# A change to a kernel

A Trainium2 kernel in raw Bass. Each change is traced through the code before it is run; then its result is given, and at the end why.

## The inputs

From the reference program:

~~~python
kernel_name = 'mk_decoder_postln_d1_seqx_r4_0fdf3f'
~~~

The reference program's inputs, by name, type and shape:

~~~text
x: float32 [8, 512, 256]
ctx_512: float32 [8, 1024, 128]
L0_attn_W_qkv: float32 [256, 3072]
L0_attn_RF: float32 [16, 64, 64]
L0_attn_W_out: float32 [1024, 256]
L0_attn_b_out: float32 [256]
L0_xattn_Wk: float32 [256, 256]
L0_xattn_bk: float32 [256]
L0_xattn_Wq: float32 [256, 256]
L0_xattn_bq: float32 [256]
L0_xattn_Wv: float32 [256, 256]
L0_xattn_bv: float32 [256]
L0_xattn_Wck: float32 [128, 256]
L0_xattn_bck: float32 [256]
L0_xattn_Wcq: float32 [256, 256]
L0_xattn_bcq: float32 [256]
L0_xattn_Wcv: float32 [128, 256]
L0_xattn_bcv: float32 [256]
L0_xattn_Wp: float32 [256, 256]
L0_xattn_bp: float32 [256]
L0_ffn_gate_w: float32 [8, 256]
L0_ffn_gate_b: float32 [8]
L0_ffn_w1: float32 [8, 1024, 256]
L0_ffn_b1: float32 [8, 1024]
L0_ffn_w2: float32 [8, 256, 1024]
L0_ffn_b2: float32 [8, 256]
~~~

## The kernel

This version passes the check below. Parts that the changes do not touch are left out, as marked.

~~~python
import numpy as np
import concourse.bass as bass
from concourse import mybir
from contextlib import ExitStack
F32 = mybir.dt.float32
F32R = mybir.dt.float32r
BF16 = mybir.dt.bfloat16
I32 = mybir.dt.int32
U32 = mybir.dt.uint32
ALU = mybir.AluOpType
ACT = mybir.ActivationFunctionType
AX = mybir.AxisListType
P = 128
B, T, C = 8, 512, 256
NT = T // P
KC = C // P
LH, LD = 16, 64
LR = LH * LD
NPAIR = LH // 2
QUAD = 32
NQ = P // QUAD
XH, XD = 16, 16
TC_, CC = 1024, 128
NTC = TC_ // P
E, HID = 8, 1024
NHC = HID // P
LN_EPS = 1e-5
STAB = 1e-6
SCALE = float(1.0 / np.sqrt(XD))
NEG = -1e30
LOWEST = -3.0e38
ROWS = 2 * XD
MAXROW = 1
MCOLS = 2 * 2 * NT
ZW = 32
HG = 2
HP = P // HG
VW = XD + 1
RW = XD + 1
JOBS = [
    ("g0", "A", 0, ("rank",)), ("ksum", "D", 1, ("kf2",)), ("norm", "D", 2, ("gate",)), ("g1", "A", 3, ("kf3",)),
    ("bc0", "D", 0, ("g0",)), ("bc1", "D", 1, ("ksum",)), ("kc0", "A", 2, ("norm",)), ("kv", "A", 3, ("g1",)),
    ("bc2", "D", 0, ("bc0",)), ("bc3", "D", 1, ("bc1",)), ("m0", "A", 2, ("kc0",)), ("m1", "A", 3, ("kv",)),
    ("attn0", "D", 0, ("bc2",)), ("attn1", "D", 1, ("bc3",)), ("vc0", "A", 2, ("m0",)), ("vc1", "A", 3, ("m1",)),
    ("kc1", "A", 0, ("attn0",)), ("x1a", "A", 1, ("attn1",)), ("x1b", "D", 1, ("attn1",)), ("qc0", "D", 2, ("vc0",)), ("q0", "A", 3, ("vc1",)),
    ("k0", "D", 0, ("kc1",)), ("v", "A", 2, ("qc0",)), ("qc1", "A", 3, ("q0",)), ("q1", "A", 3, ("q0",)),
    ("k1", "A", 2, ("v",)), ("qf0", "A", 3, ("qc1", "q1")), ("qf1", "A", 2, ("k1",)),
    ("qf2", "A", 2, ()), ("yT", "A", 3, ()), ("proj0", "D", 0, ()), ("proj1", "D", 0, ()), ("qf3", "A", 1, ()),
    ("kf0", "A", 2, ("qf2",)), ("kf1", "A", 3, ("yT",)), ("x2T", "A", 0, ("proj0", "proj1")), ("gate", "D", 2, ("kf0",)),
    ("kf2", "A", 1, ("qf3",)), ("rank", "D", 0, ("x2T",)), ("kf3", "A", 3, ("kf1",))]
NQF = 4
NJ = len(JOBS)
JN = {name: n for n, (name, _, _, _) in enumerate(JOBS)}
WHO = {name: who for name, who, _, _ in JOBS}
SLOT = {name: slot for name, _, slot, _ in JOBS}
FORMER = {name: former for name, _, _, former in JOBS}
HALF = {"x1a": 0, "x1b": 1, "qc1": 0, "q1": 1, "proj0": 0, "proj1": 1}
ACT_AT = {name: sum(who == "A" for _, who, _, _ in JOBS[:n + 1]) for name, n in JN.items()}
DVE_AT = {name: sum(who == "D" for _, who, _, _ in JOBS[:n + 1]) for name, n in JN.items()}
N_ACT, N_DVE = ACT_AT["kf3"], DVE_AT["kf3"]
STAGED = ("kc0", "kc1", "qc0", "q0", "k0", "qc1", "q1", "k1")
HB = 2
PAIRS = XH // HB
SLOTS = 4
LEAD = SLOTS - 1
BANK = 512
LOAD = 2 * 16
LANDED = {p: 2 * LOAD * (p // SLOTS + 1) for p in range(PAIRS)}
EACH = 2 * LOAD * (PAIRS // SLOTS)
MAX_SELF = [[(3, 0)], [(2, 0), (0, 384)], [(1, 0)]]
EXP_SELF = [[(0, 0)], [(1, 0), (3, 384)], [(2, 0)]]
NSELF = len(EXP_SELF)
NU = NSELF + NTC
E_COLS = [512, 512, 256] + [BANK] * NTC
NMU = 2 * NT + len(MAX_SELF)
MBANKS = 3
MAXES = NMU * HB
ERING = 4
AHEAD = 10
ROW_AFTER = 4
FIRST_ROW = 2
BEHIND = 3
LATER = 2
SWAP = (0, 1)
def head_half(j, a):
    half = a ^ SWAP[j % 4 // 2]
    return slice(half * LD, (half + 1) * LD)
FIRST_PARTS = [("v", 1, 3), ("qc1", 0, 3), ("q1", 0, 3), ("k1", 0, 3),
               ("qf0", 0, 4), ("qf0", 1, 4), ("qf1", 0, 4), ("qf1", 1, 3)]
PARTS = {"v": 2, "qf0": 2, "qf1": 2, "qf2": 2, "qf3": 2, "kf2": 2}
def heads_order():
    maxima = []
    for p in range(PAIRS):
        maxima += [("max", p, m) for m in range(MAXES)]
    for p in range(PAIRS):
        at = maxima.index(("max", p, MAXES - 1)) + 1 + (FIRST_ROW if p == 0 else ROW_AFTER if p + 1 < PAIRS else 0)
        maxima.insert(at, ("row", p, 0))
    def take(count):
        taken = []
        while maxima and (count or maxima[0][0] == "row"):
            count -= maxima[0][0] == "max"
            taken.append(maxima.pop(0))
        return taken
    order = []
    for name, part, count in FIRST_PARTS:
        order += take(count)
        order.append(("part", name, part))
    order += take(MAXES + AHEAD - sum(count for _, _, count in FIRST_PARTS))
    turns, held = [], []
    steps = PAIRS * NU
    for k in range(steps + BEHIND):
        if k < steps:
            order.append(("exp", *divmod(k, NU)))
        order += take(HB)
        kept = order[-1][0] == "keep" or order[-1 - HB][0] == "keep" or order[-1 - HB - 1][0] == "keep"
        if k >= BEHIND:
            held.append(k - BEHIND)
        if held and held[0] % NU == 0 and held[0] and kept and k + 1 < steps + BEHIND:
            continue
        for m in held:
            order.append(("weigh", *divmod(m, NU)))
            if m % NU == 0 and turns:
                order.append(turns.pop())
            if m % NU == NU - 1:
                order.append(("keep", m // NU, 0))
                turns.append(("turn", m // NU, 0))
        held = []
    assert not maxima
    return order + [("part", "qf2", 0)] + turns + [("part", "qf2", 1)]
ORDER = heads_order()
def reciprocals_later():
    order = [e for e in ORDER if e[0] in ("max", "turn")]
    for p in range(PAIRS - 1):
        at = order.index(("turn", p, 0))
        order.insert(min(at + 1 + LATER, order.index(("turn", p + 1, 0))), order[at])
        del order[at]
    return order
DVE_ORDER = reciprocals_later()
RING = [e for e in ORDER if e[0] in ("max", "row", "turn")]
RING_AT = {e: n for n, e in enumerate(RING)}
NRING, NRED = len(RING), sum(e[0] == "max" for e in RING) + 1
LAST_TURN = ("turn", PAIRS - 1, 0)
RED_AT = {e: sum(f[0] == "max" or f == LAST_TURN for f in RING[:n + 1]) for n, e in enumerate(RING)}
NEXP = PAIRS * NU
TILE = 128
TH = TILE // P
NTILE = (B * T + E * (TILE - 1)) // TILE
assert NTILE % 2 == 1
MORE = T // TILE
CR = C + 1
E_STEPS = 30
NOBODY = float(1 << 20)
BLANKS = 3
GROUP = 512 // TILE
assert NTILE * TILE >= B * T + E * (TILE - 1) - (TILE - 1)
def decoder(nc, x, xT, ctxT, wqkT, wv_l, rf, w_out, b_out, wk, bk, wq, bq, wv, bv, wck, bck, wcq, bcq,
            wcv, bcv, wp, bp, gate_wT, gate_b, w1T, b1p, w2T, b2, ident_d, mask_qk, mask_kq, sel_d, fold_d,
            tri_d, iota_d, number_d, out, nb=B):
    xs = nc.dram_tensor("xs", [NTILE, TILE, CR], F32, kind="Internal").ap()
    ctx = ExitStack()
    with ctx:
        ident = ctx.enter_context(nc.sbuf_tensor("ident", [P, P], F32))
        eid = ctx.enter_context(nc.sbuf_tensor("eid", [P, NTILE], I32))
        s_moved = ctx.enter_context(nc.semaphore("s_moved"))
        s_w2 = ctx.enter_context(nc.semaphore("s_w2"))
        s_w = [ctx.enter_context(nc.semaphore(f"s_w{i}")) for i in range(2)]
        b1s = [ctx.enter_context(nc.sbuf_tensor(f"b1s{i}", [P, NHC], F32)) for i in range(2)]
        with nc.sbuf_tensor("w2s", [P, E * NHC * C], F32) as w2s, \
                nc.sbuf_tensor("w1s0", [P, KC, HID], F32) as w1s0, nc.sbuf_tensor("w1s1", [P, KC, HID], F32) as w1s1:
            pass
        w1s = [w1s0, w1s1]
        attentions(nc, x, xT, ctxT, wqkT, wv_l, rf, w_out, b_out, wk, bk, wq, bq, wv, bv, wck, bck,
                   wcq, bcq, wcv, bcv, wp, bp, gate_wT, gate_b, w2T, ident_d, mask_qk, mask_kq, sel_d, fold_d,
                   tri_d, iota_d, number_d, ident, eid, w2s, w1s, b1s, w1T, b1p, s_moved, s_w2, s_w, xs, nb)
        experts(nc, ident, eid, w2s, w1s, b1s, s_moved, s_w2, s_w, xs, w1T, b1p, b2, out)
def attentions(nc, x, xT, ctxT, wqkT, wv_l, rf, w_out, b_out, wk, bk, wq, bq, wv, bv, wck, bck,
               wcq, bcq, wcv, bcv, wp, bp, gate_wT, gate_b, w2T, ident_d, mask_qk, mask_kq, sel_d, fold_d,
               tri_d, iota_d, number_d, ident, eid, w2s, w1s, b1s, w1T, b1p, s_moved, s_w2, s_w, xs, nb):
    ctx = ExitStack()
    with ctx:
        def sb(name, shape, dt=F32):
            return ctx.enter_context(nc.sbuf_tensor(name, shape, dt))
        def sem(name):
            return ctx.enter_context(nc.semaphore(name))
        hk = [sb(f"hk{i}", [P, T + TC_]) for i in range(SLOTS)]
        hq = [sb(f"hq{i}", [P, 2 * T]) for i in range(SLOTS)]
        va = sb("va", [P, NT, XH, VW])
        mrow = [sb(f"mrow{i}", [MCOLS, P]) for i in range(2)]
        mpad = [sb(f"mpad{i}", [P, MCOLS]) for i in range(2)]
        zt = sb("zt", [P, 2 * NT * HB, VW])
        wq_s = sb("wq_s", [P, KC, C])
        wk_s = sb("wk_s", [P, KC, C])
        wcq_s = sb("wcq_s", [P, KC, C])
        wv_s = sb("wv_s", [P, KC, C])
        with nc.sbuf_tensor("den", [P, T], F32) as den, nc.sbuf_tensor("rhi", [P, T], F32R) as rhi, \
                nc.sbuf_tensor("rT", [P, T], F32R) as rT, nc.sbuf_tensor("ahead_c", [P, 912], F32), \
                nc.sbuf_tensor("big_c", [P, 4 * LR], F32) as big_c:
            pass
        es = sb("es", [P, ERING, HB * BANK])
        vca = sb("vca", [P, NTC, XH, VW])
        sb("behind_c", [P, 272])
        big_a = sb("big_a", [P, NPAIR * T])
        with nc.sbuf_tensor("big_b", [P, NT * LR], F32) as big_b:
            pass
        stage = {"kc": sb("stage_kc", [P, KC, TC_]), "qc": sb("stage_qc", [P, KC, T]),
                 "q": sb("stage_q", [P, KC, T]), "k": sb("stage_k", [P, KC, T])}
        causal = sb("causal", [P, NT * P], BF16)
        sel = sb("sel", [P, NPAIR, P], F32R)
        lowrow = sb("lowrow", [P, 1])
        rowno = sb("rowno", [P, 1], I32)
        rowin = sb("rowin", [P, 1], I32)
        onescol = sb("onescol", [P, 1])
        wqf = sb("wqf", [P, KC, LR])
        wkf = sb("wkf", [P, KC, LR])
        wvl = sb("wvl", [P, KC, LR])
        wo = sb("wo", [P, NPAIR, C])
        wp_s = sb("wp_s", [P, KC, C])
        wck_s = sb("wck_s", [P, C])
        wcv_s = sb("wcv_s", [P, C])
        gw_s = sb("gw_s", [P, KC, E])
        bias_c = sb("bias_c", [P, 4, KC])
        bo_bc = sb("bo_bc", [P, C])
        bp_bc = sb("bp_bc", [P, C])
        bv_c = sb("bv_c", [P, 2, KC])
        gb_bc = sb("gb_bc", [P, E])
        rank8 = sb("rank8", [P, E])
        x_s = sb("x_s", [P, NT, C])
        xT_s = sb("xT_s", [P, KC, T])
        ctxT_s = sb("ctxT_s", [P, TC_])
        phiq = big_a[:].rearrange("p (j t) -> p j t", j=NPAIR)
        phik = big_b[:].rearrange("p (i r) -> p i r", i=NT)
        rfbd = big_a[:, 0:NPAIR * P].rearrange("p (j r) -> p j r", j=NPAIR)
        wqkT_s = big_b[:].rearrange("p (j c) -> p j c", j=2 * NPAIR)
        g_s = big_c[:, 0:KC * LR].rearrange("p (k r) -> p k r", k=KC)
        m_s = big_c[:, KC * LR:KC * LR + NPAIR * C].rearrange("p (j c) -> p j c", j=NPAIR)
        sel_f = big_c[:, 0:NPAIR * P].rearrange("p (j r) -> p j r", j=NPAIR)
        kvh = sb("kvh", [P, NPAIR, LD])
        ksbd = sb("ksbd", [P, NPAIR * QUAD + 4])
        xb = sb("xb", [P, NT, C])
        r_s = sb("r_s", [P, NT, C])
        stats = sb("stats", [P, NT, 6])
        mv = sb("mv", [P, 4, NT])
        nwt = sb("nwt", [P, 5, NT])
        nwi = sb("nwi", [P, 2, NT], I32)
        x1 = sb("x1", [P, NT, CR])
        x1T = sb("x1T", [P, KC, T])
        craw = [sb(f"craw{i}", [P, NT, HB, 2]) for i in range(2)]
        zk = sb("zk", [P, 2, T // 2])
        rec = sb("rec", [P, 2 * NT * HB])
        yn = sb("yn", [P, 2 * NT * HB, XD])
        y_s = sb("y_s", [P, NT, C])
        psum01 = y_s[:].rearrange("p i c -> p (i c)")
        psum23 = r_s[:].rearrange("p i c -> p (i c)")
        yT_s = g_s[:, :, 0:T]
        lg = sb("lg", [P, NT, E])
        lmax = sb("lmax", [P, NT])
        lw = sb("lw", [P, NT, E])
        tri = sb("tri", [P, P], BF16)
        ones = sb("ones", [P, P], BF16)
        onehot = sb("onehot", [P, NT, E], BF16)
        iota = sb("iota", [P, B * NT])
        number = sb("number", [P, B * NT])
        upto = sb("upto", [P, NTILE])
        full_at = sb("full_at", [P, MORE])
        below = sb("below", [P, E + 1, E])
        ranked = sb("ranked", [P, (NT + 1) * E])
        place = sb("place", [P, E])
        room = sb("room", [P, E])
        over = sb("over", [P, E])
        more = sb("more", [P, E, MORE])
        fresh = sb("fresh", [P, E])
        prior = sb("prior", [P, E + 1, E])
        first = sb("first", [P, E + 1])
        used = sb("used", [P, 1])
        anew = sb("anew", [P, E])
        apart = sb("apart", [P, E])
        where = sb("where", [P, NT, E])
        slotf = sb("slotf", [P, NT])
        slot = sb("slot", [P, NT], U32)
        begun = kvh[:].rearrange("p j r -> p (j r)")[:, 0:NTILE * E].rearrange("p (t e) -> p t e", e=E)
        owner = sb("owner", [P, NTILE])
        newer = sb("newer", [P, NTILE])
        known = sb("known", [P, NTILE])
        ps = [ctx.enter_context(nc.psum_tensor(f"ps{i}", [P, 2 * BANK], F32)) for i in range(4)]
        eslot = [ps[2], ps[3]]
        mbank = [ps[0][:, 0:BANK], ps[0][:, BANK:2 * BANK], ps[1][:, 0:BANK]]
        zbank = ps[1][:, BANK:2 * BANK]
        s_const = sem("s_const")
        s_wqk = [sem(f"s_wqk{n}") for n in range(4)]
        s_zrf = sem("s_zrf")
        s_rf = sem("s_rf")
        s_sel = sem("s_sel")
        s_zsel = sem("s_zsel")
        s_rows = sem("s_rows")
        s_setup = sem("s_setup")
        s_wprod = sem("s_wprod")
        s_x = sem("s_x")
        s_ctx = sem("s_ctx")
        s_early = sem("s_early")
        s_minus = sem("s_minus")
        s_relu = sem("s_relu")
        s_fold = sem("s_fold")
        s_tile = sem("s_tile")
        s_act = sem("s_act")
        s_dve = sem("s_dve")
        s_dstep = sem("s_dstep")
        s_xb = sem("s_xb")
        s_ln = sem("s_ln")
        s_cross = [sem(f"s_cross{i}") for i in range(SLOTS)]
        s_self = [sem(f"s_self{i}") for i in range(SLOTS)]
        s_ring = sem("s_ring")
        s_red = sem("s_red")
        s_max = sem("s_max")
        s_turned = sem("s_turned")
        s_mrow = sem("s_mrow")
        s_sc = sem("s_sc")
        s_exp = sem("s_exp")
        s_av = sem("s_av")
        s_cut = sem("s_cut")
        s_vone = sem("s_vone")
        s_past = sem("s_past")
        s_psum = sem("s_psum")
        s_keep = sem("s_keep")
        s_zt = sem("s_zt")
        s_rec = sem("s_rec")
        s_yn = sem("s_yn")
        s_ys = sem("s_ys")
# ... lines 328 to 333 left out
        def sums_of():
            return yn[:].rearrange("p (w t a) d -> p w t (a d)", w=2, t=NT)
        def cur(b, per, k):
            return b * per + (per + k)
        block = ctx.enter_context(nc.Block())
        WJ = NPAIR // 2
        LOADS = 31
        SEL_DMA = 4 * NQ
        xs_flat = xs.rearrange("t r c -> (t r c)").rearrange("(p n) -> p n", p=P)
        blank = x1[:].rearrange("p i c -> p (i c)")[:, 0:BLANKS * CR]
        NZ = NTILE * TILE // (P * BLANKS)
        assert NZ * P * BLANKS == NTILE * TILE
        @block.sync
        def _(sp):
            def const(dst, src):
                sp.dma_start(dst, src).then_inc(s_const, 16)
# ... lines 350 to 358 left out
            def load_x(b):
                sp.dma_start(x_s[:], x[b].rearrange("(i p) c -> p i c", p=P)).then_inc(s_x, 16)
                sp.dma_start(xT_s[:], xT[b].rearrange("(k p) t -> p k t", p=P)).then_inc(s_x, 16)
            def load_context(b):
                sp.dma_start(ctxT_s[:], ctxT[b]).then_inc(s_ctx, 16)
# ... lines 364 to 382 left out
            for n, src in enumerate((bk, bck, bq, bcq)):
                sp.dma_start(bias_c[:, n, :], src.rearrange("(k p) -> p k", p=P),
                             allow_slow_non_contiguous=True).then_inc(s_const, 16)
            for n, src in enumerate((bv, bcv)):
                sp.dma_start(bv_c[:, n, :], src.rearrange("(k p) -> p k", p=P),
                             allow_slow_non_contiguous=True).then_inc(s_const, 16)
            for dst, src in ((bo_bc, b_out), (bp_bc, bp), (gb_bc, gate_b)):
                const(dst[:], src.rearrange("(a c) -> a c", a=1).broadcast_to([P, dst.shape[1]]))
# ... lines 391 to 399 left out
            def staged(b, *names):
                for name in names:
                    if WHO[name] == "A":
                        sp.wait_ge(s_act, cur(b, N_ACT, ACT_AT[name]))
                    else:
                        sp.wait_ge(s_dve, cur(b, N_DVE, DVE_AT[name]))
                    sp.sem_inc(s_pace, 1)
            def load(name, p, to, col, done):
                of, first = stage[name], p % (PAIRS // 2) * HB * XD
                w = of.shape[-1]
                for u in range(2):
                    sp.dma_start(to[p % SLOTS][u * HB * ROWS:(u + 1) * HB * ROWS:2, col:col + w],
                                 of[first:first + HB * XD, p // (PAIRS // 2), :]).then_inc(done[p % SLOTS], 16)
            def load_cross_keys(p):
                load("kc", p, hk, T, s_cross)
            def load_cross_queries(p):
                load("qc", p, hq, T, s_cross)
            def load_own_queries(p):
                load("q", p, hq, 0, s_self)
            def load_own_keys(p):
                load("k", p, hk, 0, s_self)
            def place_maxima(b, p):
                sp.wait_ge(s_turned, cur(b, PAIRS, p + 1))
                sp.sem_inc(s_pace, 1)
                for a in range(HB):
                    at = a * ROWS + MAXROW
                    sp.dma_start(hq[p % SLOTS][at:at + 1, :].rearrange("p (n c) -> p n c", c=P),
                                 mrow[p % 2][a * 2 * NT:(a + 1) * 2 * NT, :]).then_inc(s_mrow, 16)
            sp.wait_ge(s_minus, SLOTS)
            with sp.Fori(0, nb) as b:
# ... lines 430 to 449 left out
                for p in range(PAIRS):
                    place_maxima(b, p)
                    if 1 <= p < PAIRS - LEAD:
                        if p == 1:
                            staged(b, "kc1", "qc1", "q1", "k1")
                        sp.wait_ge(s_sc, cur(b, NEXP, p * NU))
                        sp.sem_inc(s_pace, 1)
                        load_cross_keys(p + LEAD)
# ... lines 458 to 472 left out
        def _(pool):
# ... lines 474 to 483 left out
            def first_sum():
                nc.gpsimd.tensor_tensor(psum01, phik[:, 0, :], phik[:, 1, :], ALU.add).then_inc(s_psum, 1)
# ... lines 486 to 488 left out
            with pool.Fori(0, nb) as b:
# ... lines 490 to 501 left out
                def cut(p, n):
                    k = p * NU + n
                    pool.wait_ge(s_exp, cur(b, NEXP, k + 1))
                    pool.sem_inc(s_past, 1)
                    for j, col in EXP_SELF[n]:
                        block = es[:, k % ERING, :].rearrange("p (a c) -> p a c", a=HB)[:, :, col:col + P]
                        last = nc.gpsimd.affine_select(block, block, [[0, HB], [1, P]], ALU.is_ge, 0.0, base=0,
                                                       channel_multiplier=-1)
                    last.then_inc(s_cut, 1)
                def results(p):
                    pool.wait_ge(s_rec, b * (PAIRS - 1) + (p + 1))
                    pool.sem_inc(s_past, 1)
                    nc.gpsimd.tensor_tensor(yn[:], zt[:, :, 0:XD], rec[:].unsqueeze(2).broadcast_to([P, 2 * NT * HB, XD]),
                                            ALU.mult).then_inc(s_yn, 1)
                    pool.wait_ge(s_yn, b * (PAIRS - 1) + (p + 1))
                    pool.sem_inc(s_past, 1)
                    rows = sums_of()
                    nc.gpsimd.tensor_tensor(y_s[:, :, p * HB * XD:(p + 1) * HB * XD], rows[:, 0], rows[:, 1],
                                            ALU.add).then_inc(s_ys, 1)
                for kind, p, n in ORDER:
                    if kind == "exp" and n < NSELF:
                        cut(p, n)
                    elif kind == "turn" and p < PAIRS - 1:
                        results(p)
                pool.wait_ge(s_act, cur(b, N_ACT, ACT_AT["kf1"]))
# ... lines 527 to 536 left out
        def _(pe):
# ... lines 538 to 542 left out
            for q in range(2):
                for n in range(2):
                    pe.wait_ge(s_wqk[2 * q + n], 16)
                    for c in range(2):
                        for j in range(n * WJ, (n + 1) * WJ):
                            last = mm(ps[2 * q + c][:, j * P:(j + 1) * P], wqkT_s[:, q * NPAIR + j, c * P:(c + 1) * P],
                                      rfbd[:, j, :], start=True, stop=True)
                        if n == 1:
                            last.then_inc(s_wprod, 1)
            def ready(b, name, act=None, dve=None, hold=False):
                n = JN[name]
                a = [ACT_AT[f] - (JN[f] > n) * N_ACT for f in FORMER[name] if WHO[f] == "A"]
# ... lines 555 to 565 left out
                return ps[SLOT[name]]
            def job(b, name, fill, act=None, dve=None, hold=False):
                fill(ready(b, name, act, dve, hold)).then_inc(s_tile, 1)
            def part(b, name, n, fill):
                last = fill(ready(b, name) if n == 0 else ps[SLOT[name]], (n,))
                if n == PARTS[name] - 1:
                    last.then_inc(s_tile, 1)
            def ring_slot(b, entry):
                n = RING_AT[entry]
                if n >= MBANKS:
                    kind, p, _ = former = RING[n - MBANKS]
                    if kind == "row":
                        pe.wait_ge(s_turned, cur(b, PAIRS, p + 1))
                    elif kind == "turn" and former != LAST_TURN:
                        pe.wait_ge(s_zt, cur(b, PAIRS - 1, p + 1))
                    else:
                        pe.wait_ge(s_red, cur(b, NRED, RED_AT[former]))
                return mbank[n % MBANKS]
            def max_unit(b, p, m):
# ... lines 585 to 592 left out
                if n >= 2 * NT:
                    for t, col in MAX_SELF[n - 2 * NT]:
                        w = (t + 1) * P
                        last = mm(pb[:, col:col + w], hq[i][at, t * P:(t + 1) * P], hk[i][at, 0:w], start=True, stop=True)
                else:
                    t, half = divmod(n, 2)
                    last = mm(pb, hq[i][at, T + t * P:T + (t + 1) * P],
                              hk[i][at, T + half * BANK:T + (half + 1) * BANK], start=True, stop=True)
                last.then_inc(s_ring, 1)
            def maxima_rows(b, p):
                pb = ring_slot(b, ("row", p, 0))
                pe.wait_ge(s_max, cur(b, PAIRS, p + 1))
                tr(pb[0:MCOLS, 0:P], mpad[p % 2][:], ident[:]).then_inc(s_ring, 1)
            def exp_scores(b, p, n):
                i, k = p % SLOTS, p * NU + n
                if n == 0:
                    pe.wait_ge(s_mrow, (b * PAIRS + p + 1) * HB * 16)
# ... lines 610 to 614 left out
                for j, col in (EXP_SELF[n] if n < NSELF else [(n - NSELF, 0)]):
                    key, query, w = (j * P, j * P, T - j * P) if n < NSELF else (T + j * P, T, T)
                    for a in range(HB):
                        last = mm(pb[a][:, col:col + w], hk[i][rows[a], key:key + P], hq[i][rows[a], query:query + w],
                                  start=True, stop=True)
                last.then_inc(s_sc, 1)
            def weigh(b, p, n):
                if p == 0 and n == 0:
                    pe.wait_ge(s_vone, b + 1)
                if n == 0:
                    pe.wait_ge(s_keep, cur(b, PAIRS, p))
                e, own = es[:, (p * NU + n) % ERING], n < NSELF
                if own:
                    pe.wait_ge(s_cut, cur(b, PAIRS * NSELF, p * NSELF + n + 1))
                else:
                    pe.wait_ge(s_exp, cur(b, NEXP, p * NU + n + 1))
                z = zbank[:, 0:T // 2] if own else zbank[:, T // 2:T]
                for j, col in (EXP_SELF[n] if own else [(n - NSELF, 0)]):
                    first = j if own else 0
                    for f in range(2):
# ... lines 635 to 637 left out
                        for a in range(HB):
# ... lines 639 to 643 left out
                            last = mm(z[row:row + VW, (2 - len(tiles)) * P:2 * P], (va if own else vca)[:, j, p * HB + a, :], weights,
                                      start=n in (0, NSELF), stop=n in (NSELF - 1, NU - 1))
                last.then_inc(s_av, 1)
            def turn_results(b, p):
                pb = ring_slot(b, ("turn", p, 0))
                pe.wait_ge(s_keep, cur(b, PAIRS, p + 1))
                for w in range(2):
                    for c in range(2):
                        col = (w * 2 + c) * P
                        last = tr(pb[:, col:col + P], zk[:, w, c * P:(c + 1) * P], ident[:])
                last.then_inc(s_ring, 1)
            def qfeat(i):
                def fill(t, halves=(0, 1)):
                    for a in halves:
                        j = 2 * i + a
                        for c in range(KC):
                            last = mm(t[:, a * T:(a + 1) * T], wqf[:, c, j * P:(j + 1) * P],
                                      xT_s[:, c, :], start=c == 0, stop=c == KC - 1)
                    return last
                return fill
            def kfeat(i):
                def fill(t, halves=(0, 1)):
                    for half in halves:
                        for c in range(KC):
                            last = mm(t[:, half * 512:(half + 1) * 512], xT_s[:, c, i * P:(i + 1) * P],
                                      wkf[:, c, half * 512:(half + 1) * 512], start=c == 0, stop=c == KC - 1)
                    return last
                return fill
# ... lines 672 to 686 left out
            with pe.Fori(0, nb) as b:
                def gstep(t, m, i, half):
                    return mm(t[:, half * 512:(half + 1) * 512], x_s[:, i, m * P:(m + 1) * P],
                              phik[:, i, half * 512:(half + 1) * 512], start=i == 0, stop=i == NT - 1)
                def fsum(t, columns):
                    for j in columns:
                        last = mm(t[:, j:j + 1], psum01[:, j * P:(j + 1) * P], onescol[:], start=True, stop=True)
                    return last
                def normprod(t):
                    for j in range(NPAIR):
                        q = j % NQ * QUAD
                        last = mm(t[q:q + QUAD, 0:T], ksbd[:, j * QUAD:(j + 1) * QUAD], phiq[:, j, :],
                                  start=j < NQ, stop=j >= NPAIR - NQ)
                    return last
# ... lines 701 to 721 left out
                def kvprod(t):
                    for j in range(NPAIR):
                        for c in range(KC):
                            for a in range(2):
                                at, own = head_half(j, a), slice(j * P + a * LD, j * P + (a + 1) * LD)
                                last = mm(t[at, j * LD:(j + 1) * LD], wvl[:, c, own], g_s[:, c, own],
                                          start=c == 0, stop=c == KC - 1)
                    return last
                def kcprod(m):
                    def fill(t):
                        for half in range(2):
                            last = mm(t[:, half * 512:(half + 1) * 512], wck_s[:, m * P:(m + 1) * P],
                                      ctxT_s[:, half * 512:(half + 1) * 512], start=True, stop=True)
                        return last
                    return fill
                def mprod(k):
                    def fill(t):
                        for first in range(2):
                            for s in range(2):
                                n = 2 * s + first
                                for a in range(2):
                                    at, j = head_half(4 * k + n, a), 4 * k + n
                                    last = mm(t[a * LD:(a + 1) * LD, n * C:(n + 1) * C], kvh[at, j, :], wo[at, j, :],
                                              start=True, stop=True)
                        return last
                    return fill
                def spread(k):
                    def fill(t):
                        for a in range(2):
                            last = mm(t[:, a * T:(a + 1) * T], sel[:, 2 * k + a, :], rT[:], start=True, stop=True)
                        return last
                    return fill
# ... lines 754 to 759 left out
                job(b, "bc3", spread(3))
                job(b, "m0", mprod(0), act="kv", hold=True)
                job(b, "m1", mprod(1), hold=True)
                def attn(half):
                    def fill(t):
                        for k in range(2):
                            if half == 0 and k == 1:
                                pe.wait_ge(s_act, cur(b, N_ACT, ACT_AT["m1"]))
                                pe.wait_ge(s_dve, cur(b, N_DVE, DVE_AT["bc3"]))
                            for a in range(2):
                                i = 2 * half + a
                                for j in range(4 * k, 4 * k + 4):
                                    last = mm(t[:, a * BANK:a * BANK + C], phiq[:, j, i * P:(i + 1) * P], m_s[:, j, :],
                                              start=j == 0, stop=j == NPAIR - 1)
                        return last
# ... lines 775 to 777 left out
                def vcprod(k):
                    def fill(t):
                        for a in range(4):
                            last = mm(t[:, a * C:(a + 1) * C], ctxT_s[:, (4 * k + a) * P:(4 * k + a + 1) * P],
                                      wcv_s[:], start=True, stop=True)
                        return last
                    return fill
# ... lines 785 to 787 left out
                def turn(src):
                    def fill(t):
                        for c in range(KC):
                            for i in range(NT):
                                last = tr(t[:, c * T + i * P:c * T + (i + 1) * P], src[:, i, c * P:(c + 1) * P], ident[:])
                        return last
                    return fill
                def turn_half(src, c):
                    def fill(t):
                        for i in range(NT):
                            last = tr(t[:, i * P:(i + 1) * P], src[:, i, c * P:(c + 1) * P], ident[:])
                        return last
                    return fill
                pe.wait_ge(s_ln, cur(b, 2, 1))
                job(b, "x1a", turn_half(x1, 0))
                job(b, "x1b", turn_half(x1, 1))
                def proj(w, m, leads=False):
                    def fill(t):
                        for c in range(KC):
                            if leads and c == 1:
                                pe.wait_ge(s_dve, cur(b, N_DVE, DVE_AT["x1b"]))
                            last = mm(t[:, 0:T], w[:, c, m * P:(m + 1) * P], x1T[:, c, :],
                                      start=c == 0, stop=c == KC - 1)
                        return last
                    return fill
                def rows(src, w, tiles=range(NT)):
                    def fill(t):
                        for n, i in enumerate(tiles):
                            for c in range(KC):
                                last = mm(t[:, n * C:(n + 1) * C], src[:, c, i * P:(i + 1) * P], w[:, c, :],
                                          start=c == 0, stop=c == KC - 1)
                        return last
                    return fill
                job(b, "qc0", proj(wcq_s, 0, True), act="x1a")
                job(b, "q0", proj(wq_s, 0))
                job(b, "k0", proj(wk_s, 0))
                def values(t, halves):
                    for i in range(2 * halves[0], 2 * halves[0] + 2):
                        for c in range(KC):
                            last = mm(t[:, i * C:(i + 1) * C], x1T[:, c, i * P:(i + 1) * P], wv_s[:, c, :],
                                      start=c == 0, stop=c == KC - 1)
                    return last
                part(b, "v", 0, values)
                pe.wait_ge(s_dve, cur(b, N_DVE, DVE_AT["k0"]))
                for kind, p, n in ORDER:
# ... lines 833 to 844 left out
                    elif p in ("qc1", "q1", "k1"):
                        job(b, p, proj({"qc1": wcq_s, "q1": wq_s, "k1": wk_s}[p], 1))
                    elif p == "qf0" and n == 0:
                        pe.wait_ge(s_x, (b + 2) * 32)
                        part(b, p, n, qfeat(0))
# ... lines 850 to 862 left out
                def gate(t):
                    for i in range(NT):
                        for c in range(KC):
                            last = mm(t[:, i * E:(i + 1) * E], x1T[:, c, i * P:(i + 1) * P], gw_s[:, c, :],
                                      start=c == 0, stop=c == KC - 1)
                    return last
                job(b, "gate", gate, act="x2T")
                part(b, "kf2", 1, kfeat(2))
                def rank(t):
                    mm(t[:, 0:NT * E], tri[:], onehot[:].rearrange("p i e -> p (i e)"), start=True, stop=False)
                    for i in range(NT - 1):
                        mm(t[:, (i + 1) * E:NT * E], ones[:], onehot[:, i].unsqueeze(1).broadcast_to([P, NT - 1 - i, E]),
                           start=False, stop=i == NT - 2)
                    for i in range(NT):
                        last = mm(t[:, NT * E:(NT + 1) * E], ones[:], onehot[:, i], start=i == 0, stop=i == NT - 1)
                    return last
# ... lines 879 to 881 left out
        def _(act):
# ... lines 883 to 886 left out
            def relu_q(i, t):
                return nc.scalar.activation(phiq[:, 2 * i:2 * i + 2, :], t[:].rearrange("p (a t) -> p a t", a=2), ACT.Relu)
            def relu_k(i, t):
                return nc.scalar.activation(phik[:, i, :], t[:], ACT.Relu)
# ... lines 891 to 895 left out
            with act.Fori(0, nb) as b:
                def full(name):
                    act.wait_ge(s_tile, cur(b, NJ, JN[name] + 1))
                    if name in HALF:
                        return ps[SLOT[name]][:, HALF[name] * BANK:(HALF[name] + 1) * BANK]
                    return ps[SLOT[name]]
                t = full("g0")
                nc.scalar.activation(g_s[:, 0, :], t[:], ACT.Copy).then_inc(s_act, 1)
                def stage_part(name, bias_n):
                    m = int(name[-1])
                    of = stage[name[:-1]]
                    nc.scalar.activation(of[:, m, :], full(name)[:, 0:of.shape[-1]], ACT.Identity,
                                         bias=bias_c[:, bias_n, m:m + 1]).then_inc(s_act, 1)
# ... lines 909 to 926 left out
                def values():
                    nc.scalar.activation(va[:, :, :, 0:XD], full("v")[:].rearrange("p (i h d) -> p i h d", i=NT, h=XH),
                                         ACT.Copy).then_inc(s_act, 1)
                def maxima_rows(p):
                    n = RING_AT["row", p, 0]
                    act.wait_ge(s_ring, cur(b, NRING, n + 1))
                    nc.scalar.activation(mrow[p % 2][:], mbank[n % MBANKS][0:MCOLS, 0:P], ACT.Copy).then_inc(s_turned, 1)
                def exp_unit(p, n):
                    w, k = E_COLS[n], p * NU + n
                    act.wait_ge(s_sc, cur(b, NEXP, k + 1))
                    act.wait_ge(s_av, cur(b, NEXP, k + 1 - ERING))
                    nc.scalar.activation(es[:, k % ERING, :].rearrange("p (a c) -> p a c", a=HB)[:, :, 0:w],
                                         eslot[k % 2][:].rearrange("p (a c) -> p a c", a=HB)[:, :, 0:w],
                                         ACT.Exp, scale=SCALE).then_inc(s_exp, 1)
                def keep(p):
                    act.wait_ge(s_av, cur(b, NEXP, (p + 1) * NU))
                    if p:
                        act.wait_ge(s_ring, cur(b, NRING, RING_AT["turn", p - 1, 0] + 1))
                    nc.scalar.activation(zk[:].rearrange("p w t -> p (w t)"), zbank, ACT.Copy).then_inc(s_keep, 1)
                def turned(p):
                    s = RING_AT["turn", p, 0]
                    act.wait_ge(s_ring, cur(b, NRING, s + 1))
                    act.wait_ge(s_ys, cur(b, PAIRS, p))
                    tv = mbank[s % MBANKS].rearrange("p (n d) -> p n d", d=ZW)
                    nc.scalar.activation(zt[:], tv[:, :, 0:VW], ACT.Copy).then_inc(s_zt, 1)
                for kind, p, n in ORDER:
                    if kind == "row":
                        maxima_rows(p)
                    elif kind == "turn" and p < PAIRS - 1:
                        turned(p)
                    elif kind == "exp":
                        exp_unit(p, n)
                    elif kind == "keep":
                        keep(p)
                    elif p == "v":
                        values()
                    elif p in ("qc1", "q1", "k1"):
                        stage_part(p, {"qc1": 3, "q1": 2, "k1": 0}[p])
                    elif kind == "part" and n == 1:
                        relu_q(int(p[-1]), full(p)).then_inc(s_act, 1)
                t = full("yT")
# ... lines 968 to 976 left out
        def _(dve):
            v = nc.vector
            steps = [0]
            NSTEP = 70 - (PAIRS - 1)
            dve.sem_inc(s_ln, 2)
# ... lines 982 to 1028 left out
            def other_sums(psums):
                v.tensor_tensor(psum23, phik[:, 2, :], phik[:, 3, :], ALU.add).then_inc(s_psum, 1)
                dve.wait_ge(s_psum, psums)
                v.tensor_tensor(psum01, psum01, psum23, ALU.add).then_inc(s_psum, 1)
            dve.wait_ge(s_relu, 2 * NQF)
            other_sums(2)
            with dve.Fori(0, nb) as b:
                def step(ins):
                    steps[0] += 1
                    ins.then_inc(s_dstep, 1)
                    dve.wait_ge(s_dstep, b * NSTEP + steps[0])
                def full(name):
                    dve.wait_ge(s_tile, cur(b, NJ, JN[name] + 1))
                    if name in HALF:
                        return ps[SLOT[name]][:, HALF[name] * BANK:(HALF[name] + 1) * BANK]
                    return ps[SLOT[name]]
# ... lines 1045 to 1057 left out
                def stage_part(name, bias_n):
                    m = int(name[-1])
                    v.tensor_scalar(stage[name[:-1]][:, m, :], full(name)[:, 0:T], bias_c[:, bias_n, m:m + 1], None,
                                    ALU.add).then_inc(s_dve, 1)
# ... lines 1062 to 1065 left out
                def residual(name, half, apart=C):
                    t = full(name)
                    i = slice(2 * half, 2 * half + 2)
                    v.tensor_tensor(r_s[:, i, :], t[:, 0:2 * apart].rearrange("p (i c) -> p i c", i=2)[:, :, 0:C], xb[:, i, :],
                                    ALU.add).then_inc(s_dve, 1)
                    dve.wait_ge(s_dve, cur(b, N_DVE, DVE_AT[name]))
                    for i in range(2 * half, 2 * half + 2):
                        last = v.bn_stats(stats[:, i, :], r_s[:, i, :])
                    step(last)
                def layer_norm():
                    layer_norm_steps(v, step, r_s, x1[:, :, 0:C], stats, mv, nwt, nwi, s_ln)
# ... lines 1077 to 1086 left out
                def columns(p):
                    return mpad[p % 2][:].rearrange("p (a w t) -> p a w t", a=HB, w=2)
                def own_col(p, a, t):
                    return columns(p)[:, a, 0, t:t + 1]
                def reduce(p, m):
                    s = RING_AT["max", p, m]
                    n, a = divmod(m, HB)
                    if (n, a) == (2 * NT, 0) and p >= 2:
                        dve.wait_ge(s_ring, cur(b, NRING, RING_AT["row", p - 2, 0] + 1))
                        dve.sem_inc(s_held, 1)
# ... lines 1097 to 1112 left out
                def reciprocals(p):
                    dve.wait_ge(s_zt, cur(b, PAIRS - 1, p + 1))
                    v.reciprocal(rec[:], zt[:, :, XD]).then_inc(s_rec, 1)
# ... lines 1116 to 1128 left out
                for kind, p, n in DVE_ORDER:
                    if kind == "max":
                        reduce(p, n)
                    elif kind == "turn" and p == PAIRS - 1:
                        last_results()
                    elif kind == "turn":
# ... lines 1135 to 1152 left out
                def by_tile(of):
                    return of[:].unsqueeze(1).broadcast_to([P, NT, E])
# ... lines 1155 to 1184 left out
                other_sums(cur(b, 3, 2))
            assert steps[0] == NSTEP, steps[0]
def layer_norm_steps(v, step, src, dst, stats, mv, nwt, nwi, done, n=NT):
    even, odd = stats[:, :, 1:3], stats[:, :, 4:6]
# ... lines 1189 to 1208 left out
W_DMA = 2 * 16
def load_weights(sp, eid, w1s, b1s, w1T, b1p, done, t, i):
    e = sp.value_load(eid[0:1, bass.ds(t, 1)], min_val=0, max_val=E - 1)
    sp.dma_start(w1s[i][:], w1T[bass.ds(e, 1)].rearrange("a (k p) h -> p (a k) h", p=P)).then_inc(done[i], 16)
    sp.dma_start(b1s[i][:], b1p[bass.ds(e, 1)].rearrange("a p k -> (a p) k")).then_inc(done[i], 16)
def experts(nc, ident, eid, w2s, w1s, b1s, s_moved, s_w2, s_w, xs, w1T, b1p, b2, out):
    ctx = ExitStack()
    with ctx:
        def sb(name, shape, dt=F32):
            return ctx.enter_context(nc.sbuf_tensor(name, shape, dt))
        def sem(name):
            return ctx.enter_context(nc.semaphore(name))
# ... lines 1221 to 1234 left out
        px = ctx.enter_context(nc.psum_tensor("px", [P, 512], F32))
        ph = [ctx.enter_context(nc.psum_tensor(f"ph{i}", [P, 512], F32)) for i in range(2)]
        py = [ctx.enter_context(nc.psum_tensor(f"py{i}", [P, TH, 512], F32)) for i in range(2)]
# ... lines 1238 to 1257 left out
            def load_rows(t, i):
                sp.dma_start(xin[i][:], xs[bass.ds(t, 1)].rearrange("a (n p) c -> p (a n) c", p=P)).then_inc(s_in[i], 16)
# ... lines 1260 to 1277 left out
        def _(pool):
# ... lines 1279 to 1282 left out
            def begin(t, i, landed, former=None):
                pool.wait_ge(s_in[i], landed)
                e = pool.value_load(eid[0:1, bass.ds(t, 1)], min_val=0, max_val=E - 1)
                pool.wait_ge(s_yr, t + 1)
                nc.gpsimd.tensor_tensor(base[i][:], xin[i][:, :, 0:C],
                                        b2s[:, bass.ds(e * C, C)].unsqueeze(1).broadcast_to([P, TH, C]), ALU.add)
                if former is not None:
                    pool.wait_ge(s_out[i], former)
                    pool.sem_inc(s_sent, 1)
                nc.gpsimd.tensor_copy(home[i][:], xin[i][:, :, C]).then_inc(s_base, 1)
            def send(t, i):
                pool.wait_ge(s_base, t + 2)
                pool.sem_inc(s_past, 1)
                pool.wait_ge(s_ln, t + 1)
                pool.sem_inc(s_past, 1)
                for n in range(TH):
                    nc.gpsimd.indirect_dma_start(
                        out_rows, bass.IndirectOffsetOnAxis(home[i][:, n:n + 1], 0), yo[i][:, n, :], None,
                        bounds_check=B * T - 1, oob_is_err=False).then_inc(s_out[i], 16)
            ROWS = TH * 16
            begin(0, 0, IN_DMA)
# ... lines 1304 to 1316 left out
        def _(pe):
# ... lines 1318 to 1320 left out
            def turn(i):
                for k in range(KC):
                    for n in range(TH):
                        last = tr(px[:, k * TILE + n * P:k * TILE + (n + 1) * P], xin[i][:, n, k * P:(k + 1) * P], ident[:])
                last.then_inc(s_xt, 1)
            pe.wait_ge(s_in[0], IN_DMA)
            turn(0)
            pe.wait_ge(s_w2, W2_DMA)
            def tile(tt, i, more=True):
                e = pe.value_load(eid[0:1, bass.ds(tt * 2 + i, 1)], min_val=0, max_val=E - 1)
                pe.wait_ge(s_w[i], (tt + 1) * W_DMA)
# ... lines 1332 to 1352 left out
            with pe.Fori(0, NTILE // 2) as tt:
                for i in range(2):
                    tile(tt, i)
            tile(NTILE // 2, 0, False)
        @block.scalar
        def _(act):
            act.sem_inc(s_ha, 2 * NH2)
            def copy_turned(i):
                nc.scalar.activation(xinT[i][:], px[:, 0:KC * TILE].rearrange("p (k t) -> p k t", k=KC), ACT.Copy).then_inc(s_xc, 1)
            act.wait_ge(s_xt, 1)
            copy_turned(0)
            def tile(tt, i, more=True):
                for c in range(NH2):
                    g = i * NH2 + c
                    act.wait_ge(s_h, tt * (2 * NH2) + (2 * NH2 + g + 1))
                    for a in range(GROUP):
                        last = nc.scalar.activation(hT[i][:, GROUP * c + a, :], ph[g % 2][:, a * TILE:(a + 1) * TILE],
                                                    ACT.Relu, bias=b1s[i][:, GROUP * c + a:GROUP * c + a + 1])
                    last.then_inc(s_ha, 1)
                if more:
                    act.wait_ge(s_xt, tt * 2 + (i + 2))
                    copy_turned(1 - i)
            with act.Fori(0, NTILE // 2) as tt:
                for i in range(2):
                    tile(tt, i)
            tile(NTILE // 2, 0, False)
        @block.vector
        def _(dve):
            v = nc.vector
            steps = [0]
            dve.sem_inc(s_yr, 2)
            def tile(tt, i):
                def tile_step(ins):
                    steps[0] += 1
                    ins.then_inc(s_step, 1)
                    dve.wait_ge(s_step, tt * E_STEPS + steps[0])
                dve.wait_ge(s_y, tt * 2 + (i + 2))
                dve.wait_ge(s_base, tt * 2 + (i + 2))
# ... lines 1391 to 1398 left out
            with dve.Fori(0, NTILE // 2) as tt:
                for i in range(2):
                    tile(tt, i)
            assert steps[0] == E_STEPS, steps[0]
            steps[0] = 0
            tile(NTILE // 2, 0)
_ORDER = ("x xT ctxT wqkT wv_l rf w_out b_out wk bk wq bq wv bv wck bck wcq bcq wcv bcv wp bp "
          "gate_wT gate_b w1T b1p w2T b2 ident mask_qk mask_kq sel fold tri iota number").split()
def kernel(**inputs):
# ... lines 1408 to 1436 left out
    a["number"] = a["iota"] * P + at[:, None].astype(np.float32)
    nc = _bacc.Bacc("TRN2", target_bir_lowering=False, num_devices=1)
    arrays, args = {}, []
    for name in _ORDER:
        arrays[f"in_{name}"] = c(a[name])
        args.append(nc.dram_tensor(f"in_{name}", a[name].shape, mybir.dt.from_np(a[name].dtype), kind="ExternalInput").ap())
    args.append(nc.dram_tensor("out_0", (B, T, C), F32, kind="ExternalOutput").ap())
# ... lines 1444 to 1447 left out
~~~

## The check

Each version is built for the chip and then run in the instruction-level simulator with its race detector on. The run must end, and the outputs must be finite and agree with the reference within bounds. A version can fail by a data race, a semaphore race, a deadlock, NaN or inf, wrong values, a read of memory that it has not written, or a refusal by the build. The simulator fills memory that was never written with NaN and refuses most reads of bytes that still belong to an earlier tile. The race detector takes semaphore waits and drains, with what follows from them, as order. Queue order serves between TensorE's matmuls and transposes, except in the row-tile case below; on another engine it does not order a compute instruction's write after an earlier compute instruction's read, whatever the distance. It also counts as data races, when nothing orders them, two engines on one PSUM bank and 32-partition quadrant, reads included; two matmuls from different row tiles of one tiling mode into one bank and quadrant; and two Pool instructions in which different Q7 cores both read or both write the same 16 partitions, the cores being counted from each operand's start partition. A wait on an engine's compute instruction covers its earlier compute instructions. Most reads of SBUF or PSUM bytes last written under another tensor's name are refused, padding included.

## Change 1, to the kernel above

~~~diff
--- before.py
+++ after.py
@@ -76,7 +76,8 @@
 MBANKS = 3
 MAXES = NMU * HB
 ERING = 4
-AHEAD = 10
+AHEAD = 8
+MORE_FIRST = 4
 ROW_AFTER = 4
 FIRST_ROW = 2
 BEHIND = 3
@@ -106,24 +107,25 @@
         order += take(count)
         order.append(("part", name, part))
     order += take(MAXES + AHEAD - sum(count for _, _, count in FIRST_PARTS))
-    turns, held = [], []
+    turns, held, kept = [], [], False
     steps = PAIRS * NU
     for k in range(steps + BEHIND):
         if k < steps:
             order.append(("exp", *divmod(k, NU)))
-        order += take(HB)
-        kept = order[-1][0] == "keep" or order[-1 - HB][0] == "keep" or order[-1 - HB - 1][0] == "keep"
+        order += take(HB + (k < MORE_FIRST))
         if k >= BEHIND:
             held.append(k - BEHIND)
-        if held and held[0] % NU == 0 and held[0] and kept and k + 1 < steps + BEHIND:
+        if kept and k < steps:
+            kept = False
             continue
         for m in held:
             order.append(("weigh", *divmod(m, NU)))
-            if m % NU == 0 and turns:
-                order.append(turns.pop())
             if m % NU == NU - 1:
                 order.append(("keep", m // NU, 0))
+                kept = True
                 turns.append(("turn", m // NU, 0))
+        if held and held[0] % NU == 0 and turns:
+            order.append(turns.pop())
         held = []
     assert not maxima
     return order + [("part", "qf2", 0)] + turns + [("part", "qf2", 1)]
~~~

### Trace

1. The diff, in order.
- Constants: `AHEAD` goes from 10 to 8 and `MORE_FIRST = 4` is new. They set how many maxima precede the exponentials.
- `turns, held, kept`: `kept` becomes a flag instead of a look back into `order`.
- `take(HB + (k < MORE_FIRST))`: three maxima for k = 0..3, then two. This moves ring positions in `mbank`, with `s_ring`, `s_red`, `s_turned` and `s_zt`.
- The skip becomes `if kept and k < steps`. It touches `weigh`, `s_av`, `es` and `zbank`.
- `turn` is emitted after all held weighs of that trip instead of after the first.
No buffer, shape or semaphore is added.

2. Do the totals still close? `NMU` = 11, `MAXES` = 22, `NU` = 11, `steps` = 88, and there are 176 maxima. `FIRST_PARTS` takes 27 and the following take gives 3 (it gave 5), so 30 precede k = 0. Trips 0..3 bring 42 (formerly 40), and two per trip reach 176 at k = 70 (formerly 71). `assert not maxima` holds. `NRING` stays 176 + 8 + 8 = 192.

3. First trips. Row 0 stands after 24 maxima, still inside the `FIRST_PARTS` takes, so `exp(0,0)` still follows it. At k = 3 `held` is [0]. `held[0] % NU == 0` is true but `turns` is empty, so nothing is popped.

4. Middle trips. At k = 13 `weigh(0,10)` and `keep 0` are emitted, and `kept` becomes True. At k = 14 `held` is [11]; the flag clears and the trip is skipped. At k = 15 come `weigh(1,0)`, `weigh(1,1)` and turn 0. Formerly turn 0 sat between these two weighs. `turn_results` needs `s_keep` for p+1, which `weigh(1,0)` already waited for through `cur(b, PAIRS, p)` with p = 1. The turn writes an `mbank`, while the weighs write `zbank`, the second half of `ps[1]`. The groups are therefore not disturbed.

5. Last trips. `keep 5` falls at k = 68 and turn 5 at k = 70; `keep 6` falls at k = 79. The old test looked at `order[-1]`, `[-3]` and `[-4]`; with no maxima left it missed the keep and did not skip k = 80. The new flag skips k = 80, and k = 81 emits weighs 77 and 78 and turn 6. Weigh 87 and `keep 7` come at k = 90, and turn 7 is left for the return. Every weigh appears exactly once.

6. Can the new skip at 80 deadlock the four-slot `es` ring? PE issues exp 80, exp 81, weigh 77. ACT's exp 80 waits for `s_av` covering weigh 76, issued at k = 79. Its exp 81 waits for weigh 77, which PE issues after its own exp 81 scores. Those scores need the former `eslot` freed by exp 79, which ACT has run after weigh 75. The `exp_scores` wait line itself is left out, but this is the same shape as the skips at 14, 25 and so on. Weigh 77 needs cut (7,0), which precedes `results(6)` in Pool's order, and `keep 6`, which needs only weigh 76 and turn 5. No cycle appears.

7. Slot reuse for keys and queries: maxima run two ahead of before. Pair 4 begins with max 88, at k = 27. Its load follows `place_maxima(b, 1)` and `s_sc` at 11. Row 1 stands after 48 maxima, at k = 6, so the load can be reached. Pair 7 begins with max 154, at k = 60; its load needs row 4 (114 maxima, k = 39) and `s_sc` at 44. Both are earlier in PE's order. The load into slot (p-1) % 4 waits for the last exp of pair p-1, which is behind all its maxima in PE.

8. `mrow[p % 2]` is overwritten by ACT with only an `s_ring` wait. Is the DMA of pair p-2 done? Row p for p = 1..6 comes at k = 11p - 5, and row 7 at k = 70. `exp(p-2, 0)` comes at 11(p-2), and there PE waits `s_mrow` at `(b * PAIRS + p + 1) * HB * 16` with p-2 for p. For p = 2 it is 17 against 0; for p = 7 it is 70 against 55. The transpose of row p follows that wait, and ACT waits for the transpose, so the reuse is ordered. Each row also precedes its own `exp(p,0)`.

9. The ring tail changes. Formerly entries 186..191 were turn 5, two maxima, row 7, turn 6, turn 7. Now they are max, max, row 7, turn 5, turn 6, turn 7. Turn 5 (bank 0) waits `s_red` for entry 186, turn 6 (bank 1) waits `s_red` for 187, and turn 7 (bank 2) has row 7 as former and waits `s_turned` at 8. Row 7 needs `s_max`, with all maxima reduced by DVE; no reduction waits for turn 5, since DVE now has turn 5 after them. ACT meets row 7 before `turned(5)`, the same order as PE.

10. No ring entry now waits on `s_zt` for turn 5, whose bank 0 is next written by `proj0` or `proj1` in `ps[0]`. Is ACT's read of it finished? `turn_results(7)` waits `s_keep` for `keep 7`. ACT runs `keep 7` after `turned(5)` and `turned(6)`, and a wait on an ACT instruction covers its earlier ones. PE reaches the projections after that wait. Banks 0 and 1 are thus both free, whatever the left-out `ready` lines add.

11. `DVE_ORDER`: turns 0..4 move two maxima later as before. For turn 5 the `min` picks the index of turn 6, so it stays put. `reciprocals(p)` waits for `s_zt`, which ACT raises after `s_ys` reaches p; `rec` and `zt` are then no longer read by Pool. PE's third entry after a turn waits `s_zt`, and ACT's `turned` depends only on earlier entries and `results(p-1)`. The chain closes.

12. `mpad` reuse: DVE at m = 16 waits for row p-2, far ahead in the ring. `zk`: `keep(p)` waits for turn p-1, which PE emits at k = 11p + 4, before weigh (p,10). The inner lines of `reduce`, `weigh` and `last_results` are left out; the visible ones of `reduce` and `last_results` index through `RING_AT`, which is recomputed.

13. Weighing: the change reorders one shared list that PE, ACT, DVE and Pool derive from, and the counts agree. The riskiest new access is the reuse of bank 0 after turn 5. It is closed by `pe.wait_ge(s_keep, cur(b, PAIRS, p + 1))` at the last turn. The forecast is a pass, with a small remainder for the left-out lines.

Verdict before the run: it passes the check (chance of passing: 92 in 100).

### Result

The version passed the check. It also gave the right result on a Trainium2 chip.

## Why change 1 passed

A near version deadlocked:

~~~text
DeadlockException: Deadlock detected!
simulate(): machine quiescent with 15 timeline(s) still parked — deadlock:
  Core 0: PE waits for ACT, ACT waits for PE.
  The program has branches, so an instruction said to be still to come may never run.
  Core 0: PE is stuck at I-2776 (Matmult, kernel.py:619): s_exp (Sem142) is 169 and must be >= 170. ACT I-3087 (Activation, kernel.py:939) adds 1 on each pass of its loop, and ACT is stuck in that loop at I-3590; 87 more instructions would add to it.
[cut]
~~~

From that version to this one:

~~~diff
--- before.py
+++ after.py
@@ -108,5 +108,5 @@
         order.append(("part", name, part))
     order += take(MAXES + AHEAD - sum(count for _, _, count in FIRST_PARTS))
-    turns, held = [], []
+    turns, held, kept = [], [], False
     steps = PAIRS * NU
     for k in range(steps + BEHIND):
@@ -114,8 +114,8 @@
             order.append(("exp", *divmod(k, NU)))
         order += take(HB + (k < MORE_FIRST))
-        kept = any(e[0] == "keep" for e in order[-2 - HB:])
         if k >= BEHIND:
             held.append(k - BEHIND)
-        if held and held[0] % NU == 0 and held[0] and kept and k + 1 < steps + BEHIND:
+        if kept and k < steps:
+            kept = False
             continue
         for m in held:
@@ -123,4 +123,5 @@
             if m % NU == NU - 1:
                 order.append(("keep", m // NU, 0))
+                kept = True
                 turns.append(("turn", m // NU, 0))
         if held and held[0] % NU == 0 and turns:
~~~

PE, ACT, DVE and Pool walk lists cut from `heads_order()`, so the risk is how long weighs are held back at a pair's start. In `exp_unit`, `act.wait_ge(s_av, cur(b, NEXP, k + 1 - ERING))` with `ERING` = 4 makes exp 81 need weigh 77. PE may therefore issue only a little past exp 81 before weigh 77.

Here keep 6 falls at k = 79 and sets the flag. At k = 80 `if kept and k < steps` sees it, `kept = False` clears it, and k = 81 issues exp 81, then weighs 77 and 78: one skip.

The near version tested `any(e[0] == "keep" for e in order[-2 - HB:])`, the last four entries. The maxima end at k = 70, so after that a skipped trip adds one entry, its exp. Keep 6 stays in that window at k = 80, 81 and 82. PE's order then has exp 83 before weigh 77.

The message fits: `NEXP` is 88, so in the first pass 169 = 88 + 81 means exps 0 to 80 are done, and 170 asks for exp 81. ACT's exp 81 waits for weigh 77, behind PE's stuck instruction. That this is the score matmul of exp 83, taking over exp 81's `eslot[k % 2]`, is likely: that wait line is left out. The rule comes from the code's own waits.

The trace in hindsight. The forecast was right. Steps 5 and 6 decided it: the flag skips k = 80 alone, and exp 81 finds weigh 77 issued behind its own scores. That is the exact place where the near version jams. Steps 9 and 10 close the moved ring tail: entries 189, 190 and 191 take banks 0, 1 and 2, and keep 7 follows `turned(5)`. Recounts agree: 27 + 3 maxima, 42 after k = 3, 176 at k = 70, 192 ring entries. Step 6 rested on the left-out `eslot` wait in `exp_scores`, and step 12 on left-out lines of `reduce`, `weigh` and `last_results`. The simulator pass settles those doubts for the checker, and the separate chip run gave the right result.

To carry over. When a shared issue order decides to hold work back by looking at its last few entries, run the trips where filler entries have ended. Count how many trips in a row are skipped and compare with the ring depth that the exponentials' wait allows.
